# A change to a kernel

A Trainium2 kernel in raw Bass. Each change is traced through the code before it is run; then its result is given, and at the end why.

## The inputs

From the reference program:

~~~python
kernel_name = 'mk_xattn_ffn_d4_seqx_r8_d6fe4b'
~~~

The reference program's inputs, by name, type and shape:

~~~text
x: float32 [16, 56, 128]
ctx_1024: float32 [16, 1500, 128]
mask_BxS2_bk0: bool [16, 1500]
L0_xattn_Wq: float32 [128, 128]
L0_ffn_Wg: float32 [128, 8]
L0_ffn_bg: float32 [8]
L0_ffn_W1: float32 [8, 128, 512]
L0_ffn_b1: float32 [8, 512]
L0_ffn_W2: float32 [8, 512, 128]
L0_ffn_b2: float32 [8, 128]
L1_xattn_Wq1: float32 [128, 128]
L1_xattn_Wk1: float32 [128, 128]
L1_xattn_Wv1: float32 [128, 128]
L1_xattn_Wq2: float32 [128, 128]
L1_xattn_Wk2: float32 [128, 128]
L1_xattn_Wv2: float32 [128, 128]
L1_xattn_fc1_w: float32 [128, 128]
L1_xattn_fc1_b: float32 [128]
L1_xattn_fc2_w: float32 [128, 128]
L1_xattn_fc2_b: float32 [128]
L1_xattn_ln1_g: float32 [128]
L1_xattn_ln1_b: float32 [128]
L1_xattn_ln2_g: float32 [128]
L1_xattn_ln2_b: float32 [128]
L1_xattn_ln3_g: float32 [128]
L1_xattn_ln3_b: float32 [128]
L1_ffn_w_gate: float32 [384, 128]
L1_ffn_w_up: float32 [384, 128]
L1_ffn_w_down: float32 [128, 384]
L2_xattn_Wq: float32 [128, 1024]
L2_xattn_bq: float32 [1024]
L2_xattn_Wv: float32 [128, 1024]
L2_xattn_bv: float32 [1024]
L2_xattn_Wfc: float32 [1152, 128]
L2_xattn_bfc: float32 [128]
L2_xattn_gamma: float32 [128]
L2_xattn_beta: float32 [128]
L2_ffn_Win: float32 [128, 64]
L2_ffn_bin_: float32 [64]
L2_ffn_W1: float32 [64, 16]
L2_ffn_b1: float32 [64, 16]
L2_ffn_W2: float32 [64, 16]
L2_ffn_b2: float32 [64]
L2_ffn_Wout: float32 [64, 128]
L2_ffn_bout: float32 [128]
L3_xattn_W_Q: float32 [128, 128]
L3_xattn_b_Q: float32 [128]
L3_xattn_W_K: float32 [128, 128]
L3_xattn_b_K: float32 [128]
L3_xattn_W_V: float32 [128, 128]
L3_xattn_b_V: float32 [128]
L3_xattn_W_O: float32 [128, 128]
L3_xattn_b_O: float32 [128]
L3_ffn_router_w: float32 [128, 8]
L3_ffn_w1: float32 [8, 128, 512]
L3_ffn_b1: float32 [8, 512]
L3_ffn_w2: float32 [8, 512, 128]
L3_ffn_b2: float32 [8, 128]
L3_ffn_gamma: float32 [8, 128]
L3_ffn_beta: float32 [8, 128]
~~~

## The kernel

This version passes the check below. Parts that the changes do not touch are left out, as marked.

~~~python
from contextlib import ExitStack
import numpy as np
import concourse.bass as bass
from concourse import mybir
F32 = mybir.dt.float32
F32R = mybir.dt.float32r
I32 = mybir.dt.int32
U8 = mybir.dt.uint8
ALU = mybir.AluOpType
ACT = mybir.ActivationFunctionType
X_AXIS = mybir.AxisListType.X
XY_AXES = mybir.AxisListType.XY
BATCH, TOK, D = 16, 56, 128
PAIRS = BATCH // 2
HALF = 64
KEYS = 1500
CHUNK = 125
CHUNKS = KEYS // CHUNK
EVEN = CHUNK // 16 * 16
BANKS = 3
BANK_KEYS = KEYS // BANKS
# ... lines 22 to 25 left out
EXPERTS, FF = 8, 512
FCHUNKS = FF // 128
FFN1 = 384
GCHUNKS = FFN1 // 128
QBLOCK = 32
# ... lines 31 to 33 left out
HALF_TOK = BATCH // 2 * TOK
SETS = 4
SET_ROWS = HEADS // SETS * TOK
VCOLS = 9
PART = CHUNKS // 2
# ... lines 39 to 43 left out
class Chain:
    def __init__(self, eng, sem):
        self.eng, self.sem, self.n, self.base = eng, sem, 0, 0
    def __call__(self, ins):
        self.n += 1
        ins.then_inc(self.sem, 1)
        self.eng.wait_ge(self.sem, self.base + self.n)
# ... lines 51 to 59 left out
def run_steps(eng, total, lag, unroll, step, peeled=0):
# ... lines 61 to 72 left out
class Stack:
# ... lines 74 to 76 left out
    def sem(self, ctx, name):
        sem = ctx.enter_context(self.nc.semaphore(f"{self.stage}_{name}"))
        if self.stage != "all":
            self.used.append(sem.num)
        return sem
# ... lines 82 to 91 left out
            def _(g):
                for run in runs:
                    g.sem_clear(range(run[0], run[-1] + 1))
    def sb(self, ctx, name, shape, dt=F32):
        return ctx.enter_context(self.nc.sbuf_tensor(f"{self.stage}_{name}", shape, dt))
# ... lines 97 to 105 left out
    chain(v.scalar_tensor_tensor(out=out, in0=tt, scalar=2.25, in1=out, op0=ALU.add, op1=ALU.mult))
    chain(v.tensor_tensor(y2, out, out, ALU.mult))
    chain(v.tensor_tensor(tt, y2, far, ALU.mult))
    chain(v.scalar_tensor_tensor(out=y2, in0=tt, scalar=5.0 / 3.0, in1=tt, op0=ALU.add, op1=ALU.mult))
    chain(v.scalar_tensor_tensor(out=out, in0=y2, scalar=1.25, in1=out, op0=ALU.add, op1=ALU.mult))
def layer_norm(v, chain, dst, src, w, eps, ready=None):
# ... lines 112 to 128 left out
class Kernel(Stack):
    def norm_scratch(self, ctx):
        return (self.sb(ctx, "stats", [128, PAIRS, 6]), self.sb(ctx, "mv", [128, PAIRS, 2]),
                self.sb(ctx, "rstd", [128, PAIRS]), self.sb(ctx, "nwork", [128, 5, PAIRS]))
    def setup(self):
        nc, t = self.nc, self.t
        self.stage = "init"
# ... lines 136 to 142 left out
            def _(v):
                chain = Chain(v, step)
                v.memset(ident[:, :], 0.0)
                v.memset(blockm[:, :], NEG)
                v.memset(valid[:, :], 0.0)
                v.memset(pick[:, :], 0.0)
                v.memset(ones[:, :], 1.0)
                v.memset(rowmask[:, :], 1.0)
                chain(v.memset(X[:, :, :], 0.0))
                v.memset(blockm[0:HALF, 0:HALF], 0.0)
                v.memset(blockm[HALF:128, HALF:128], 0.0)
                v.memset(valid[0:HALF, 0:TOK], 1.0)
                v.memset(valid[HALF:128, HALF:HALF + TOK], 1.0)
                v.memset(pick[0:1, 0:HALF], 1.0)
                v.memset(pick[HALF:HALF + 1, HALF:128], 1.0).then_inc(zeroed, 1)
            @block.gpsimd
            def _(g):
                chain = Chain(g, marked)
                g.iota(kidx[:, :], [[1, HALF]], base=0, channel_multiplier=0,
                       allow_small_or_imprecise_dtypes=True)
                chain(g.iota(e_idx[:, :, :], [[0, PAIRS], [1, EXPERTS]], base=-EXPERTS, channel_multiplier=0,
                             allow_small_or_imprecise_dtypes=True))
                g.wait_ge(zeroed, 1)
                chain(g.affine_select(out=ident[:, :], in_=ident[:, :], compare_op=ALU.not_equal, fill=1.0,
                                      base=0, pattern=[[-1, 128]], channel_multiplier=1))
                chain(g.affine_select(out=blockm[:, :], in_=blockm[:, :], compare_op=ALU.is_ge, fill=NEG,
                                      base=0, pattern=[[-1, 128]], channel_multiplier=1))
                for p in (0, HALF):
                    chain(g.affine_select(out=rowmask[p:p + HALF, :], in_=rowmask[p:p + HALF, :],
                                          compare_op=ALU.is_ge, fill=0.0, base=TOK - 1, pattern=[[0, 1]],
                                          channel_multiplier=-1))
            @block.sync
            def _(sp):
                xv = t["x"].rearrange("(t two) q d -> two q t d", two=2)
                sp.wait_ge(zeroed, 1)
                for par in range(2):
                    sp.dma_start(X[HALF * par:HALF * par + TOK, :, :], xv[par]).then_inc(x_in, 16)
                sp.wait_ge(x_in, 32)
    def local_attention(self, stage, self_keys, load_ahead=None):
        nc, t = self.nc, self.t
        self.stage = stage
        X, XN, ident, blockm, PS = self.X, self.XN, self.ident, self.blockm, self.PS
        scale = 1.0 / np.sqrt(8.0) if self_keys else 1.0 / np.sqrt(float(D))
        with ExitStack() as ctx:
            XT = self.sb(ctx, "XT", [128, PAIRS, 128])
# ... lines 188 to 197 left out
            red = self.sb(ctx, "red", [128, 4, PAIRS])
# ... lines 199 to 340 left out
    def moe(self, stage, final, ahead=(), home=None):
        nc, t = self.nc, self.t
        self.stage = stage
        X, XN, ident, PS = self.X, self.XN, self.ident, self.PS
        W1, W2 = (t["L3_ffn_w1"], t["L3_ffn_w2"]) if final else (t["L0_ffn_W1"], t["L0_ffn_W2"])
        B1 = t["b1T3"] if final else t["b1T0"]
        with ExitStack() as ctx:
            XT = self.sb(ctx, "XT", [128, PAIRS, 128])
            HT = self.sb(ctx, "HT", [128, FCHUNKS, PAIRS, 2, HALF])
            w1 = [self.sb(ctx, f"w1_{s}", [128, FF]) for s in range(2)]
            if home is None:
                home = self.sb(ctx, "home", [128, 4 * FF + 2 * PAIRS * 128], F32R)
            w1h, w1l = ([home[:, FF * (2 * x + s):FF * (2 * x + s) + FF] for s in range(2)] for x in range(2))
            XTh, XTl = (home[:, 4 * FF + PAIRS * 128 * x:4 * FF + PAIRS * 128 * (x + 1)].rearrange(
                "p (t m) -> p t m", m=128) for x in range(2))
            w2 = [self.sb(ctx, f"w2_{s}", [128, FCHUNKS, D]) for s in range(2)]
            b1 = self.sb(ctx, "b1", [128, EXPERTS, FCHUNKS])
            wg = self.sb(ctx, "wg", [128, EXPERTS])
            if not final:
                bg = self.sb(ctx, "bg", [128, EXPERTS])
            add = self.sb(ctx, "add", [EXPERTS, D])
            G = self.sb(ctx, "G", [128, PAIRS, EXPERTS])
            GT = self.sb(ctx, "GT", [EXPERTS, PAIRS, 128])
            lg = self.sb(ctx, "lg", [128, 6, PAIRS, EXPERTS])
            red = self.sb(ctx, "red", [128, 6, PAIRS])
            ln = self.norm_scratch(ctx)
# ... lines 367 to 376 left out
            w_slot = [self.sem(ctx, f"w_slot{s}") for s in range(2)]
            w_used = [self.sem(ctx, f"w_used{s}") for s in range(2)]
            w1_high, w1_split = ([self.sem(ctx, f"{n}{s}") for s in range(2)] for n in ("w1_high", "w1_split"))
            xth_in, xtl_in = self.sem(ctx, "xth_in"), self.sem(ctx, "xtl_in")
            h_ps, h_in = self.sem(ctx, "h_ps"), [self.sem(ctx, f"h_in{k}") for k in range(4)]
            y_ps = [self.sem(ctx, f"y_ps{s}") for s in range(2)]
            y_used = [self.sem(ctx, f"y_used{s}") for s in range(2)]
            xb_in = [self.sem(ctx, f"xb_in{s}") for s in range(2)]
            block = ctx.enter_context(nc.Block())
            flat = lambda a: a[:, :, :].rearrange("p t m -> p (t m)")
            SETUP_DMAS = 5 if final else 4
            @block.sync
            def _(sp):
# ... lines 390 to 399 left out
                bulk = list(ahead)
# ... lines 401 to 417 left out
            def _(pe):
# ... lines 419 to 442 left out
                def experts(i):
                    for s in range(2):
# ... lines 445 to 449 left out
                        for half in range(2):
                            for c in range(FCHUNKS):
                                wait_for(pe, h_in[c], 4 * i + (2 * s + half))
                                high, low = (x[:, 4 * half:4 * half + 4, :].rearrange(
                                    "p t (a q) -> p (t a) q", a=2)[:, :, 0:TOK] for x in (XTh, XTl))
                                cols, h = slice(128 * c, 128 * c + 128), PS[:, c, 0:HALF_TOK]
                                pe.matmul(h, w1h[s][:, cols], high, start=True, stop=False)
                                pe.matmul(h, w1h[s][:, cols], low, start=False, stop=False)
                                pe.matmul(h, w1l[s][:, cols], high, start=False, stop=True).then_inc(h_ps, 1)
# ... lines 459 to 462 left out
                        wait_for(pe, y_used[s], i)
                        for half in range(2):
                            for c in range(FCHUNKS):
                                pe.wait_ge(h_in[c], 4 * i + 2 * s + half + 1)
# ... lines 467 to 472 left out
                            mm.then_inc(y_ps[s], 1)
                        pe.wait_ge(y_ps[s], 2 * i + 2)
# ... lines 475 to 479 left out
            def _(act):
                for k in range(2):
                    act.wait_ge(xt_ps, k + 1)
                    act.copy(flat(XT)[:, 512 * k:512 * k + 512], PS[:, k, :]).then_inc(xt_in, 1)
                for k in range(2):
                    act.copy(flat(XTh)[:, 512 * k:512 * k + 512], PS[:, k, :]).then_inc(xth_in, 1)
                act.wait_ge(l_ready, 1)
                act.activation(lg[:, 4, :, :], lg[:, 5, :, :], ACT.Exp).then_inc(p_ready, 1)
                act.wait_ge(h_zero, 1)
                act.wait_ge(w_in, 16 * SETUP_DMAS)
                def experts(i):
                    for s in range(2):
                        for half in range(2):
                            if half == 0:
                                wait_for(act, w_used[1 - s], i + s)
                            for c in range(FCHUNKS):
                                act.wait_ge(h_ps, 16 * i + 8 * s + 4 * half + c + 1)
                                settle(act, self.passed)
                                act.activation(
                                    HT[:, c, 4 * half:4 * half + 4, :, 0:TOK].rearrange("p t a q -> p (t a) q"),
                                    PS[:, c, 0:HALF_TOK].rearrange("p (t q) -> p t q", q=TOK), ACT.Gelu,
                                    bias=b1[:, bass.ds(2 * i + s, 1), c]).then_inc(h_in[c], 1)
                        if isinstance(i, int) and s == 0:
                            for k in range(2):
                                act.wait_ge(gt_ps, k + 1)
                                act.copy(GT[:, 4 * k:4 * k + 4, :].rearrange("p t m -> p (t m)"),
                                         PS[0:EXPERTS, 6 + k, :]).then_inc(gt_in, 1)
                expert_pairs(act, experts)
            @block.gpsimd
            def _(g):
                g.memset(HT[:, :, :, :, TOK:HALF], 0.0).then_inc(h_zero, 1)
                def split_w1(i, s):
                    g.wait_ge(w_slot[s], 32 * i + 32)
                    wait_for(g, w_used[s], i)
                    settle(g, self.passed)
                    g.tensor_copy(w1h[s][:, :], w1[s][:, :]).then_inc(w1_high[s], 1)
# ... lines 516 to 518 left out
                if final:
                    def pair(i):
                        for s in range(2):
                            split_w1(i, s)
                            if isinstance(i, int) and s == 0:
                                g.wait_ge(w_in, 16 * SETUP_DMAS)
                                g.wait_ge(xn_ready, 2)
                            wait_for(g, y_used[s], i)
# ... lines 527 to 536 left out
            def _(v):
                chain = Chain(v, step)
                layer_norm(v, chain, XN, X, ln, 1e-5, xn_ready)
                for k in range(2):
                    v.wait_ge(xth_in, k + 1)
                    v.tensor_tensor(flat(XTl)[:, 512 * k:512 * k + 512], PS[:, k, :],
                                    flat(XTh)[:, 512 * k:512 * k + 512], ALU.subtract).then_inc(xtl_in, 1)
                v.wait_ge(lg_ps, 1)
# ... lines 545 to 548 left out
                v.sem_inc(g_ready, 1)
# ... lines 550 to 552 left out
                def experts(i):
                    for s in range(2):
# ... lines 555 to 557 left out
                        if first:
                            chain.base -= extra
                            v.wait_ge(add_ps, 2)
# ... lines 561 to 563 left out
                            v.sem_inc(g_in, 1)
                            chain.base, chain.n = chain.base + extra, 0
                        Y = PS[:, 4 + 2 * s:6 + 2 * s, :].rearrange("p a (j m) -> p (a j) m", m=128)
                        v.wait_ge(y_ps[s], 2 * i + 2)
                        if final:
                            v.wait_ge(xb_in[s], i + 1)
                            stats, mv, rstd, work = ln
                            chain(v.tensor_tensor(R[:, :, :], Y, XB[s][:, :, :], ALU.add))
                            v.sem_inc(y_used[s], 1)
# ... lines 573 to 579 left out
                            rsqrt(v, chain, rstd[:, :], mv[:, :, 1], 1e-6, [work[:, k, :] for k in range(5)])
                            chain(v.tensor_tensor(gscale[:, :], rstd[:, :],
                                                  G[:, :, bass.ds(2 * i + s, 1)].rearrange("p t a -> p (t a)"),
                                                  ALU.mult))
                            for p in range(PAIRS):
                                last = v.tensor_scalar(R[:, p, :], R[:, p, :], mv[:, p, 0:1],
                                                       gscale[:, p:p + 1], ALU.subtract, ALU.mult)
                            chain(last)
                            chain(v.tensor_tensor(
                                R[:, :, :], R[:, :, :],
                                gamma[:, bass.ds(2 * i + s, 1), :].to_broadcast([128, PAIRS, D]), ALU.mult))
                            chain(v.tensor_tensor(X[:, :, :], X[:, :, :], R[:, :, :], ALU.add))
                        else:
                            for p in range(PAIRS):
                                last = v.scalar_tensor_tensor(
                                    out=X[:, p, :], in0=Y[:, p, :], scalar=G[:, p, bass.ds(2 * i + s, 1)],
                                    in1=X[:, p, :], op0=ALU.mult, op1=ALU.add)
                            chain(last)
# ... lines 598 to 603 stand in the diff
        L, cand, best, L2, P, less = (lg[:, k, :, :] for k in range(6))
        if bias is None:
            chain(v.tensor_copy(L, logits))
        else:
            chain(v.tensor_tensor(L, logits, bias[:, :].unsqueeze(1).to_broadcast(shape), ALU.add))
        chain(v.tensor_reduce(red[:, 0, :], L, X_AXIS, ALU.max))
        v.tensor_tensor(less, L, wide(red[:, 0, :]), ALU.subtract).then_inc(l_ready, 1)
        for k, (src, hit) in enumerate(((L, best), (L2, cand))):
            if k:
                chain(v.tensor_reduce(red[:, 0, :], src, X_AXIS, ALU.max))
            chain(v.tensor_tensor(cand, src, wide(red[:, 0, :]), ALU.is_equal))
            chain(v.tensor_tensor(cand, cand, self.e_idx[:, :, :], ALU.mult))
            chain(v.tensor_reduce(red[:, 1 + k, :], cand, X_AXIS, ALU.min))
            chain(v.tensor_tensor(hit, self.e_idx[:, :, :], wide(red[:, 1 + k, :]), ALU.is_equal))
            if not k:
                chain(v.scalar_tensor_tensor(out=L2.rearrange("p t e -> p (t e)"),
                                             in0=hit.rearrange("p t e -> p (t e)"), scalar=NEG,
                                             in1=L.rearrange("p t e -> p (t e)"), op0=ALU.mult, op1=ALU.add))
        chain(v.tensor_tensor(best, best, cand, ALU.add))
        v.wait_ge(p_ready, 1)
        chain(v.tensor_tensor(G[:, :, :], P, best, ALU.mult))
        chain(v.tensor_reduce(red[:, 3, :], G[:, :, :] if final else P, X_AXIS, ALU.add))
        chain(v.reciprocal(red[:, 4, :], red[:, 3, :]))
        chain(v.tensor_tensor(G[:, :, :], G[:, :, :], wide(red[:, 4, :]), ALU.mult))
    def layer_one(self, l2):
        t = self.t
        self.stage = "l1"
        with ExitStack() as whole:
            WQ = self.sb(whole, "WQ", [128, 3 * FFN1])
            ctx = whole.enter_context(ExitStack())
# ... lines 634 to 638 left out
            w_in, ffn_in = self.sem(ctx, "w_in"), self.sem(ctx, "ffn_in")
            def load_ahead(sp):
                for k, src in enumerate((t["Wq2T"], t["Wk2T"], t["L1_xattn_Wv2"], t["L1_xattn_fc1_w"],
                                         t["L1_xattn_fc2_w"])):
                    sp.dma_start(w[:, k, :], src).then_inc(w_in, 16)
                sp.dma_start(col[:, :], t["L1_xattn_fc1_b"].unsqueeze(1)).then_inc(w_in, 16)
                sp.dma_start(row[:, :], t["L1_xattn_fc2_b"].partition_broadcast(128)).then_inc(w_in, 16)
# ... lines 646 to 657 left out
    def cross_attention(self, w, col, row, gb, w_in, W, WQ, ffn_in, l2):
        nc, t = self.nc, self.t
        self.stage = "l1c"
        X, XN, ident, PS = self.X, self.XN, self.ident, self.PS
        scale = 1.0 / float(np.sqrt(8.0))
        with ExitStack() as ctx:
            XT = self.sb(ctx, "XT", [128, PAIRS, 128])
# ... lines 665 to 668 left out
            P = l2.P
# ... lines 670 to 673 left out
            ln = self.norm_scratch(ctx)
            COUNT, LENGTH, TOP, BIAS, SUM, INV = range(6)
            (fold_ps, fold_in, xt_ps, xt_in, qt_ps, qt_in, xr_in, e_ps, cnt_in, len_ps, len_in,
             pad_in, top_in, p_in, pt_ps, pt_in, o_ps, o_in, step, ot_ps, ot_in, z_ps,
             n2_ready, h_ps, h_in, y_ps) = (self.sem(ctx, n) for n in (
# ... lines 679 to 683 left out
            flat = lambda a: a[:, :, :].rearrange("p t m -> p (t m)")
            @block.sync
            def _(sp):
                for n in range(SLOTS, PAIRS):
                    sp.wait_ge(e_ps, n - SLOTS + 1)
                    self.load_features(sp, l2, n)
                    sp.wait_ge(o_ps, n - SLOTS + 1)
                    self.load_keys(sp, l2, n)
                sp.wait_ge(o_ps, PAIRS - 1)
                self.load_head_weights(sp, l2)
            @block.gpsimd
            def _(g):
                g.iota(kidx[:, :], [[1, KEYS]], base=0, channel_multiplier=0,
                       allow_small_or_imprecise_dtypes=True).then_inc(kidx_in, 1)
                g.wait_ge(w_in, 16 * 11)
                g.wait_ge(n2_ready, 1)
                g.tensor_tensor(XR[:, :, :], XN[:, :, :], row[:, :].unsqueeze(1).to_broadcast([128, PAIRS, D]),
                                ALU.add).then_inc(xr_in, 1)
            @block.tensor
            def _(pe):
                pe.wait_ge(w_in, 16 * 11)
                pe.matmul(PS[:, 7, 0:128], w[:, 0, :], w[:, 1, :], start=True, stop=True).then_inc(fold_ps, 1)
                for k in range(2):
                    for j in range(4):
                        mm = pe.transpose(PS[:, k, 128 * j:128 * j + 128], XN[:, 4 * k + j, :], ident[:, :])
                    mm.then_inc(xt_ps, 1)
                pe.wait_ge(fold_in, 1)
                for k in range(2):
                    pe.wait_ge(xt_in, k + 1)
# ... lines 713 to 715 left out
                def one(n, u, known):
                    if live(known, 0, PAIRS):
                        pe.wait_ge(l2.feat_in[n % SLOTS], n // SLOTS * 32 + 32)
# ... lines 719 to 727 left out
                    if live(known, 1, PAIRS):
                        pe.wait_ge(p_in, n)
                        for b in range(BANKS):
                            for j in range(4):
                                at = CHUNK * (4 * b + j)
# ... lines 733 to 741 left out
                    if live(known, 1, PAIRS):
                        pe.wait_ge(pt_in, 3 * n)
                        pe.wait_ge(l2.keys_in[(n - 1) % SLOTS], (n - 1) // SLOTS * 64 + 64)
# ... lines 745 to 780 left out
            def _(act):
# ... lines 782 to 811 left out
                for k in range(2):
                    act.wait_ge(h_ps, k + 1)
                    act.activation(flat(QT)[:, 512 * k:512 * k + 512], PS[:, 6 + k, :], ACT.Relu,
                                   bias=col[:, 0:1]).then_inc(h_in, 1)
# ... lines 816 to 870 left out
    def dequantised_weights(self, v, chain, W, WQ, wmax):
        wb = W[:, :].rearrange("p (n k) -> p n k", k=QBLOCK)
        wq = WQ[:, :].rearrange("p (n k) -> p n k", k=QBLOCK)
        wide = lambda r: r.unsqueeze(2).to_broadcast([128, 3 * FFN1 // QBLOCK, QBLOCK])
# ... lines 875 to 881 left out
        self.stage = "all"
        b = Buffers()
        b.raw_in, b.w_in = self.sem(ctx, "raw_in"), self.sem(ctx, "w2_in")
        b.feat_in, b.keys_in = ([self.sem(ctx, f"{n}{s}") for s in range(SLOTS)] for n in ("feat_in", "keys_in"))
        self.stage = "l2"
        b.QP = self.sb(ctx, "QP", [128, BATCH * ROWS])
        b.CH = self.sb(ctx, "CH", [128, HEADS, D])
# ... lines 889 to 891 left out
        b.both = both = self.sb(ctx, "cTs", [128, 2 * KEYS + 2 * HEADS * D], F32R)
        b.P = [self.sb(ctx, f"P{s}", [128, KEYS]) for s in range(2)]
        b.XT = self.sb(ctx, "XT", [128, PAIRS, 128])
# ... lines 895 to 898 left out
    def head_weights(self, ctx, b):
        self.stage = "l2"
# ... lines 901 to 906 left out
        piece = lambda a, i, n: a[:, n * i:n * i + n]
# ... lines 908 to 913 left out
        b.bias, b.bo = self.sb(ctx, "bias", [HEADS // 2, 2, 128]), self.sb(ctx, "bo", [128, 1])
    def load_head_weights(self, sp, b):
        t = self.t
        for k, src in (("wqT", t["WqT2"]), ("wvT", t["WvT2"]), ("wo", t["L2_xattn_Wfc"][0:HEADS * 64])):
# ... lines 918 to 939 left out
    def quantised_ffn(self, WQ, l2):
        nc, t = self.nc, self.t
        self.stage = "l1q"
        X, XN, ident, PS = self.X, self.XN, self.ident, self.PS
        with ExitStack() as ctx:
            XT = self.sb(ctx, "XT", [128, 2, HALF_TOK])
# ... lines 946 to 951 left out
            red = self.sb(ctx, "red", [128, 5])
            sc = self.sb(ctx, "sc", [128, 5, 2])
            ln = self.norm_scratch(ctx)
# ... lines 955 to 964 left out
            half = lambda a, g: a[:, :, g, :]
# ... lines 966 to 968 left out
            def _(sp):
                self.load_context(sp, l2, 0)
            @block.gpsimd
            def _(g):
                g.memset(BD[:, :, :], 0.0)
                g.memset(minus[:, :], -ROUND).then_inc(blank, 1)
# ... lines 975 to 1191 left out
        self.stage = "l2"
# ... lines 1193 to 1206 left out
        self.stage = "l2fold"
        X, XN, ident, PS = self.X, self.XN, self.ident, self.PS
        scale = 1.0 / float(np.sqrt(64.0))
        with ExitStack() as ctx:
            XTh, XTl = (self.sb(ctx, n, [128, PAIRS, 128], F32R) for n in ("XTh", "XTl"))
# ... lines 1212 to 1239 left out
            def _(act):
                act.wait_ge(b.raw_in, 32)
                act.copy(b.cTh[:, 0, :], b.cT[:, :]).then_inc(b.high_in, 1)
                act.copy(b.cc[:, 0, :, 0, :], b.c[:, :].rearrange("k (c d) -> k c d", d=D)).then_inc(b.high_in, 1)
                for k in range(2):
                    act.wait_ge(xt_ps, k + 1)
                    act.copy(flat(XTh)[:, 512 * k:512 * k + 512], PS[:, 2 + k, :]).then_inc(xt_in, 1)
                    act.copy(flat(b.XT)[:, 512 * k:512 * k + 512], PS[:, 2 + k, :]).then_inc(xt_in, 1)
                for n in range(0, 2 * HEADS, 2):
                    act.wait_ge(q_ps, n + 1)
                    dst, src = queries(n)
                    act.activation(dst, src, ACT.Identity, bias=b.cq[:, n // 2:n // 2 + 1], scale=scale
                                   ).then_inc(q_in, 1)
            @block.gpsimd
            def _(g):
                g.wait_ge(xn_ready, 2)
                g.wait_ge(b.high_in, 2)
                raw = b.c[:, :].rearrange("k (c d) -> k c d", d=D)
                for k in range(2):
                    half = slice(k * (KEYS // 2), (k + 1) * (KEYS // 2))
                    g.tensor_tensor(b.cTl[:, 0, half], b.cT[:, half], b.cTh[:, 0, half], ALU.subtract
                                    ).then_inc(b.split, 1)
                for k in range(2):
                    some = slice(k * (CHUNKS // 2), (k + 1) * (CHUNKS // 2))
                    g.tensor_tensor(b.cc[:, 0, some, 1, :], raw[:, some, :], b.cc[:, 0, some, 0, :], ALU.subtract
                                    ).then_inc(b.split, 1)
            @block.vector
            def _(v):
                chain = Chain(v, step)
                layer_norm(v, chain, XN, X, ln, 1e-5, xn_ready)
                for k in range(2):
                    v.wait_ge(xt_in, 2 * k + 2)
                    v.tensor_tensor(flat(XTl)[:, 512 * k:512 * k + 512], PS[:, 2 + k, :],
                                    flat(XTh)[:, 512 * k:512 * k + 512], ALU.subtract).then_inc(xtl_in, 1)
                for n in range(1, 2 * HEADS, 2):
                    v.wait_ge(q_ps, n + 1)
                    dst, src = queries(n)
                    v.tensor_scalar(dst, src, scale, b.cq[:, n // 2:n // 2 + 1], ALU.mult, ALU.add
                                    ).then_inc(ql_in, 1)
    def attend(self, b):
        nc, t = self.nc, self.t
        self.stage = "l2att"
        QP, QH, QL, cT, c, cTh, cTl, cc, P = b.QP, b.QH, b.QL, b.cT, b.c, b.cTh, b.cTl, b.cc, b.P
        raw_in, high_in, split = b.raw_in, b.high_in, b.split
        load_context = lambda sp, n: self.load_context(sp, b, n)
        ident, PS = self.ident, self.PS
        with ExitStack() as ctx:
            PT = self.sb(ctx, "PT", [CHUNK, CHUNKS, 4, 2, 128], F32R)
            PLACE = (0, 1, 2, 3, 0, 1, 2, 3, 1, 0, 2, 1, 3, 2)
# ... lines 1289 to 1299 left out
            UNROLL = 2 * BT
# ... lines 1301 to 1306 left out
            def piece(u):
                r = (u - 3) % BT
                if r == BT - 1:
                    return 3, 1, range(CHUNKS)
                return (3, 2, range(CHUNKS // 2)) if r % 2 == 0 else (4, 2, range(CHUNKS // 2, CHUNKS))
# ... lines 1312 to 1314 left out
            def _(sp):
                def load(n, u, known):
                    if known is None or 1 <= known < BATCH:
                        sp.wait_ge(split, 4 * n)
                        load_context(sp, n)
                run_steps(sp, BATCH, 2, 2, load)
# ... lines 1321 to 1496 left out
    def combine_halves(self, b, heads, tokens):
        nc, t = self.nc, self.t
        self.stage = "l2m"
        CH, cout, wx = b.CH, b.cout, b.wx
        X, XN, ident, PS = self.X, self.XN, self.ident, self.PS
        JJ, HP = INNER // 2, PAIRS // 2
# ... lines 1503 to 1505 left out
            XT = self.sb(ctx, "XT", [128, PAIRS * 128])
            win = self.sb(ctx, "win", [128, 2, M2])
            bin_ = self.sb(ctx, "bin", [128, 1])
            cols = self.sb(ctx, "cols", [128, 3, JJ])
# ... lines 1510 to 1528 left out
            def _(sp):
                for k, name in ((1, "beta"), (0, "gamma")):
                    sp.dma_start(gb[:, k, :], t["L2_xattn_" + name].partition_broadcast(128)).then_inc(gb_in, 16)
                for par in range(2):
                    rows = slice(M2 * par, M2 * par + M2)
                    sp.dma_start(win[:, par, :], t["L2_ffn_Win"]).then_inc(w_in, 16)
                    sp.dma_start(bin_[rows, :], t["L2_ffn_bin_"].unsqueeze(1)).then_inc(w_in, 16)
                    sp.dma_start(wout[rows, :], t["L2_ffn_Wout"]).then_inc(w_in, 16)
                    for k, name in enumerate(("W1", "b1", "W2")):
                        sp.dma_start(cols[rows, k, :], t[f"L2_ffn_{name}_halves"][par]).then_inc(w_in, 16)
                sp.dma_start(b2[:, :], t["L2_ffn_b2"].unsqueeze(1)).then_inc(w_in, 16)
                sp.dma_start(bout[:, :], t["L2_ffn_bout"].unsqueeze(1)).then_inc(w_in, 16)
            @block.gpsimd
            def _(g):
                g.wait_ge(gb_in, 32)
                g.tensor_tensor(X[:, :, :], X[:, :, :], gb[:, 1, :].unsqueeze(1).to_broadcast([128, PAIRS, D]),
                                ALU.add).then_inc(xb_in, 1)
# ... lines 1546 to 1579 left out
                def outputs(k):
                    pe.wait_ge(yt_in, k + 1)
                    turned(2 * k, lambda j: YT[:, 512 * k + 128 * j:512 * k + 128 * j + 128], y_ps)
# ... lines 1583 to 1611 left out
                def outputs(k):
                    act.wait_ge(yt_ps, k + 1)
                    act.activation(YT[:, cols_of(k)], PS[:, 6 - 5 * k, :], ACT.Identity, bias=ccol[:, 0:1]
                                   ).then_inc(yt_in, 1)
# ... lines 1616 to 1678 left out
        self.stage = "l3"
# ... lines 1680 to 1686 left out
    def attend_sets(self, OC, cout, WOS, wos_in):
        nc, t = self.nc, self.t
        self.stage = "l3att"
        X, XN, ident, PS = self.X, self.XN, self.ident, self.PS
        scale = 1.0 / float(np.sqrt(8.0))
        GROUPS = BATCH * SETS
        LAG, UNROLL = 5, 2 * SETS
# ... lines 1694 to 1696 left out
        with ExitStack() as ctx:
# ... lines 1698 to 1713 left out
            XT = self.sb(early, "XT", [128, PAIRS, 128])
# ... lines 1715 to 1803 left out
            def _(pe):
# ... lines 1805 to 1825 left out
                def one(n, u, known):
# ... lines 1827 to 1830 left out
                    def rows(places):
                        s = u // SETS
                        for p in places:
                            half, i = p // BANKS, p % BANKS
# ... lines 1835 to 1856 left out
                    def turned(part):
# ... lines 1858 to 1862 left out
                        for k in range(PART):
# ... lines 1864 to 1868 left out
                            at = CHUNK * (PART * part + k)
# ... lines 1870 to 1936 left out
            def values_out(act, b, s, i, bank):
                src = PS[0:CHUNK, bank, :].rearrange("p (x j) -> p x j", j=8)
# ... lines 1939 to 1941 left out
            def _(act):
# ... lines 1943 to 1957 left out
                def one(n, u, known):
# ... lines 1959 to 1967 left out
                    def outputs():
                        a = (u - 2) % SETS
                        act.wait_ge(o_ps, n - 1)
                        act.copy(OC[:, bass.ds((n - 2) // SETS, 1), a, :], PS[:, 6 + u % 2, 0:TOK].unsqueeze(1)
                                 ).then_inc(o_in, 1)
# ... lines 1973 to 2041 left out
            def _(v):
                chain = Chain(v, step)
                def low_keys(b, s, i, bank):
                    at = slice(BANK_KEYS * i, BANK_KEYS * i + BANK_KEYS)
                    v.wait_ge(kh_in, b * BANKS + i + 1)
                    v.scalar_tensor_tensor(out=kl[s][:, at], in0=PS[:, bank, 0:BANK_KEYS], scalar=bk[:, 0:1],
                                           in1=kh[s][:, at], op0=ALU.add, op1=ALU.subtract).then_inc(kl_in, 1)
# ... lines 2049 to 2051 left out
                v.tensor_copy(somew[:, :], some[:, 1:2].to_broadcast([BATCH, 128])).then_inc(some_in, 1)
# ... lines 2053 to 2058 left out
                v.tensor_scalar(fcol[:, :], PS[:, 0, 0:BATCH], scale, None, ALU.mult).then_inc(fcol_in, 1)
# ... lines 2060 to 2074 left out
                def one(n, u, known):
                    b, g = n // SETS, u % SETS
                    now = live(known, 0, GROUPS)
                    def tops(places):
                        for p in places:
                            half, i = p // BANKS, p % BANKS
# ... lines 2081 to 2096 left out
                    half = {SETS - 1: 0, 0: 1}.get(g)
                    if half is not None and live(known, 2 * SETS - 1 + half, GROUPS):
                        v.wait_ge(den_in, (n - half) // SETS)
# ... lines 2100 to 2105 left out
                    if now:
# ... lines 2107 to 2113 left out
                        v.tensor_tensor(negs[:, u % 2, :, 2], negm[:, u % 2, :], negs[:, u % 2, :, 1],
                                        ALU.subtract).then_inc(negs_in, 1)
                run_steps(v, GROUPS, LAG, UNROLL, one, peeled=1)
    def join_sets(self, OC, cout, WOS):
        nc = self.nc
        self.stage = "l3comb"
        X, ident, PS = self.X, self.ident, self.PS
        with ExitStack() as ctx:
            ZT = self.sb(ctx, "ZT", [128, BATCH, HALF])
            zeroed, zt_ps, zt_in, z_ps, step = (
                self.sem(ctx, n) for n in ("zeroed", "zt_ps", "zt_in", "z_ps", "step"))
            block = ctx.enter_context(nc.Block())
            @block.gpsimd
            def _(g):
                g.memset(ZT[:, :, TOK:HALF], 0.0).then_inc(zeroed, 1)
            @block.tensor
            def _(pe):
                for h in range(2):
                    for g in range(SETS):
                        mm = pe.matmul(PS[:, 4 + h, 0:HALF_TOK], WOS[:, g, :], OC[:, 8 * h:8 * h + 8, g, :],
                                       start=(g == 0), stop=(g == SETS - 1))
                    mm.then_inc(zt_ps, 1)
                pe.wait_ge(zeroed, 1)
                for h in range(2):
                    pe.wait_ge(zt_in, h + 1)
                    for j in range(4):
                        mm = pe.transpose(PS[:, 6 + h, 128 * j:128 * j + 128],
                                          ZT[:, 8 * h + 2 * j:8 * h + 2 * j + 2, :].rearrange("p a q -> p (a q)"),
                                          ident[:, :])
                    mm.then_inc(z_ps, 1)
            @block.scalar
            def _(act):
                for h in range(2):
                    act.wait_ge(zt_ps, h + 1)
                    act.activation(ZT[:, 8 * h:8 * h + 8, 0:TOK],
                                   PS[:, 4 + h, 0:HALF_TOK].rearrange("p (b q) -> p b q", q=TOK), ACT.Identity,
                                   bias=cout[:, 0:1]).then_inc(zt_in, 1)
            @block.vector
            def _(v):
                for h in range(2):
                    v.wait_ge(z_ps, h + 1)
                    at = X[:, 4 * h:4 * h + 4, :]
                    v.tensor_tensor(at, PS[:, 6 + h, :].rearrange("p (j m) -> p j m", m=128), at, ALU.add
                                    ).then_inc(step, 1)
                v.wait_ge(step, 2)
    def store(self):
        nc = self.nc
        self.stage = "store"
        with ExitStack() as ctx:
            stored = self.sem(ctx, "stored")
            block = ctx.enter_context(nc.Block())
            @block.sync
            def _(sp):
                ov = self.out.rearrange("(t two) q d -> two q t d", two=2)
                for par in range(2):
                    sp.dma_start(ov[par], self.X[HALF * par:HALF * par + TOK, :, :]).then_inc(stored, 16)
                sp.wait_ge(stored, 32)
def xattn_ffn_layers(nc, t, out):
    k = Kernel(nc, t, out)
    with ExitStack() as ctx:
        k.stage = "all"
        k.passed = k.sem(ctx, "passed")
        k.X, k.XN = k.sb(ctx, "X", [128, PAIRS, D]), k.sb(ctx, "XN", [128, PAIRS, D])
        k.ident, k.blockm, k.valid, k.pick, k.ones = (
            k.sb(ctx, n, [128, 128]) for n in ("ident", "blockm", "valid", "pick", "ones"))
        k.rowmask, k.kidx = k.sb(ctx, "rowmask", [128, 1]), k.sb(ctx, "kidx", [128, HALF])
        k.e_idx = k.sb(ctx, "e_idx", [128, PAIRS, EXPERTS])
        k.PS = ctx.enter_context(nc.psum_tensor("PS", [128, 8, 512], F32))
        k.setup()
        k.local_attention("l0a", False)
        with ExitStack() as whole:
            l2 = k.head_buffers(whole)
            with ExitStack() as early:
                k.head_weights(early, l2)
                ahead = []
# ... lines 2189 to 2195 stand in the diff
        k.clear_used()
        k.small_head_attention()
        k.moe("l3f", True)
        k.store()
def arrange(inputs):
    a = {k: np.ascontiguousarray(v) for k, v in inputs.items() if k != "mask_BxS2_bk0"}
    a["mask"] = np.ascontiguousarray(inputs["mask_BxS2_bk0"])
    def turned(name, axes=(1, 0)):
        return np.ascontiguousarray(np.transpose(a[name], axes))
    a["ctxT"] = turned("ctx_1024", (0, 2, 1))
    a["WqT0"] = turned("L0_xattn_Wq")
    a["Wq1T"], a["Wk1T"] = turned("L1_xattn_Wq1"), turned("L1_xattn_Wk1")
    a["Wq2T"], a["Wk2T"] = turned("L1_xattn_Wq2"), turned("L1_xattn_Wk2")
    a["WqT2"], a["WvT2"] = turned("L2_xattn_Wq"), turned("L2_xattn_Wv")
    a["WqT3"], a["WkT3"], a["WvT3"] = (turned(f"L3_xattn_W_{x}") for x in "QKV")
    a["WoT2"] = np.ascontiguousarray(a["L2_xattn_Wfc"][0:HEADS * 64].T)
    a["WoT3"] = turned("L3_xattn_W_O")
    for name in ("W1", "b1", "W2"):
        a[f"L2_ffn_{name}_halves"] = np.ascontiguousarray(
            np.transpose(a[f"L2_ffn_{name}"].reshape(M2, INNER // 2, 2), (2, 0, 1)))
    for n, name in ((0, "L0_ffn_b1"), (3, "L3_ffn_b1")):
        a[f"b1T{n}"] = np.ascontiguousarray(
            np.transpose(a[name].reshape(EXPERTS, FCHUNKS, 128), (2, 0, 1)))
    return a
def kernel(**inputs):
# ... lines 2221 to 2224 left out
    t = {k[3:]: nc.dram_tensor(k, v.shape, mybir.dt.from_np(v.dtype), kind="ExternalInput").ap()
# ... lines 2226 to 2230 left out
~~~

## The check

Each version is built for the chip and then run in the instruction-level simulator with its race detector on. The run must end, and the outputs must be finite and agree with the reference within bounds. A version can fail by a data race, a semaphore race, a deadlock, NaN or inf, wrong values, a read of memory that it has not written, or a refusal by the build. The simulator fills memory that was never written with NaN and refuses most reads of bytes that still belong to an earlier tile.

## Change 1, to the kernel above

~~~diff
--- before.py
+++ after.py
@@ -598,6 +598,241 @@
                             v.sem_inc(y_used[s], 1)
                         assert chain.n == per_expert, chain.n
                 expert_pairs(v, experts)
+    def first_experts(self, ahead, l2):
+        nc, t = self.nc, self.t
+        self.stage = "l0f"
+        X, XN, ident, PS = self.X, self.XN, self.ident, self.PS
+        RING = 6
+        with ExitStack() as ctx:
+            XT = self.sb(ctx, "XT", [128, PAIRS, 128])
+            acc = XT[:, :, :].rearrange("p t (a q) -> p (t a) q", a=2)
+            piece = lambda at, n: l2.both[:, at:at + n]
+            w1h, w1l, w2h, w2l = ([piece(FF * (2 * x + s), FF) for s in range(2)] for x in range(4))
+            XTh, XTl = (piece(8 * FF + PAIRS * 128 * x, PAIRS * 128).rearrange("p (t m) -> p t m", m=128)
+                        for x in range(2))
+            hf = [l2.P[i // 3][:, HALF_TOK * (i % 3):HALF_TOK * (i % 3) + HALF_TOK] for i in range(RING)]
+            hh, hl = (self.sb(ctx, n, [128, 2, FCHUNKS, HALF_TOK], F32R) for n in ("hh", "hl"))
+            w1 = [self.sb(ctx, f"w1_{s}", [128, FF]) for s in range(2)]
+            w2 = [self.sb(ctx, f"w2_{s}", [128, FCHUNKS, D]) for s in range(2)]
+            GB = [self.sb(ctx, f"GB{s}", [128, BATCH, TOK]) for s in range(2)]
+            GT = l2.XT[0:EXPERTS, :, :].rearrange("p t m -> p (t m)")[:, 0:BATCH * TOK]
+            tmp = l2.CH[:, :, :].rearrange("p h d -> p (h d)")[:, KEYS:KEYS + HALF_TOK]
+            b1 = self.sb(ctx, "b1", [128, EXPERTS, FCHUNKS])
+            wg, bg = self.sb(ctx, "wg", [128, EXPERTS]), self.sb(ctx, "bg", [128, EXPERTS])
+            add = self.sb(ctx, "add", [EXPERTS, D])
+            G = self.sb(ctx, "G", [128, PAIRS, EXPERTS])
+            lg = self.sb(ctx, "lg", [128, 6, PAIRS, EXPERTS])
+            red = self.sb(ctx, "red", [128, 6, PAIRS])
+            ln = self.norm_scratch(ctx)
+            (w_in, xn_ready, xt_ps, xt_in, xth_in, xtl_in, lg_ps, l_ready, p_ready, g_ready, gt_ps, gt_in, add_ps,
+             h_ps, h_in, hh_in, hl_in, y_ps, y_used, sum_in, x_ps, step) = (self.sem(ctx, n) for n in (
+                 "w_in", "xn_ready", "xt_ps", "xt_in", "xth_in", "xtl_in", "lg_ps", "l_ready", "p_ready", "g_ready",
+                 "gt_ps", "gt_in", "add_ps", "h_ps", "h_in", "hh_in", "hl_in", "y_ps", "y_used", "sum_in", "x_ps",
+                 "step"))
+            w_slot = [self.sem(ctx, f"w_slot{s}") for s in range(2)]
+            w_high, w_split = ([self.sem(ctx, f"{n}{s}") for s in range(2)] for n in ("w_high", "w_split"))
+            gb_in = [self.sem(ctx, f"gb_in{s}") for s in range(2)]
+            gt_out = self.sem(ctx, "gt_out")
+            spread = nc.dram_tensor("l0f_gates", (EXPERTS, BATCH * TOK), F32).ap()
+            block = ctx.enter_context(nc.Block())
+            flat = lambda a: a.rearrange("p t m -> p (t m)")
+            tokens = lambda a, half: a[:, 4 * half:4 * half + 4, :].rearrange("p t (a q) -> p (t a) q", a=2)[
+                :, :, 0:TOK]
+            group = lambda e, half, c: 2 * FCHUNKS * e + FCHUNKS * half + c
+            @block.sync
+            def _(sp):
+                bulk = list(ahead)
+                def weights(e):
+                    s = e % 2
+                    if e >= 2:
+                        sp.wait_ge(w_split[s], e // 2 * 2)
+                    sp.dma_start(w1[s][:, :], t["L0_ffn_W1"][e]).then_inc(w_slot[s], 16)
+                    sp.dma_start(w2[s][:, :, :], t["L0_ffn_W2"][e].rearrange("(c f) d -> f c d", f=128)
+                                 ).then_inc(w_slot[s], 16)
+                def gates_spread(e):
+                    if e == 0:
+                        sp.wait_ge(gt_in, 2)
+                        sp.dma_start(spread, GT).then_inc(gt_out, 16)
+                        sp.wait_ge(gt_out, 16)
+                    if e >= 2:
+                        sp.wait_ge(y_used, 2 * e - 2)
+                    sp.dma_start(GB[e % 2][:, :, :].rearrange("p b q -> p (b q)"),
+                                 spread[e].partition_broadcast(128)).then_inc(gb_in[e % 2], 16)
+                weights(0)
+                sp.dma_start(b1[:, :, :], t["b1T0"]).then_inc(w_in, 16)
+                sp.dma_start(wg[:, :], t["L0_ffn_Wg"]).then_inc(w_in, 16)
+                sp.dma_start(add[:, :], t["L0_ffn_b2"]).then_inc(w_in, 16)
+                sp.dma_start(bg[:, :], t["L0_ffn_bg"].partition_broadcast(128)).then_inc(w_in, 16)
+                weights(1)
+                gates_spread(0)
+                gates_spread(1)
+                for e in range(2, EXPERTS):
+                    weights(e)
+                    gates_spread(e)
+                    bulk.pop(0)(sp)
+                while bulk:
+                    bulk.pop(0)(sp)
+            @block.tensor
+            def _(pe):
+                pe.wait_ge(w_in, 64)
+                for k in range(2):
+                    pe.wait_ge(xn_ready, k + 1)
+                    for j in range(4):
+                        mm = pe.transpose(PS[:, k, 128 * j:128 * j + 128], XN[:, 4 * k + j, :], ident[:, :])
+                    mm.then_inc(xt_ps, 1)
+                pe.wait_ge(xt_in, 2)
+                for p in range(PAIRS):
+                    mm = pe.matmul(PS[:, 6, 8 * p:8 * p + 8], XT[:, p, :], wg[:, :], start=True, stop=True)
+                mm.then_inc(lg_ps, 1)
+                def hidden(e):
+                    s = e % 2
+                    pe.wait_ge(w_split[s], e // 2 * 2 + 1)
+                    if e == 0:
+                        pe.wait_ge(xtl_in, 2)
+                    for half in range(2):
+                        for c in range(FCHUNKS):
+                            i = group(e, half, c)
+                            if i >= FCHUNKS:
+                                pe.wait_ge(h_in, i - FCHUNKS + 1)
+                            cols, h = slice(128 * c, 128 * c + 128), PS[:, c, 0:HALF_TOK]
+                            pe.matmul(h, w1h[s][:, cols], tokens(XTh, half), start=True, stop=False)
+                            pe.matmul(h, w1h[s][:, cols], tokens(XTl, half), start=False, stop=False)
+                            pe.matmul(h, w1l[s][:, cols], tokens(XTh, half), start=False, stop=True
+                                      ).then_inc(h_ps, 1)
+                def outputs(e):
+                    s = e % 2
+                    pe.wait_ge(w_split[s], e // 2 * 2 + 2)
+                    for half in range(2):
+                        if e >= 2:
+                            pe.wait_ge(y_used, 2 * e - 4 + half + 1)
+                        elif e == 1:
+                            pe.wait_ge(sum_in, half + 1)
+                        y = PS[:, 4 + 2 * s + half, 0:HALF_TOK]
+                        for c in range(FCHUNKS):
+                            pe.wait_ge(hl_in, group(e, half, c) + 1)
+                            cols = slice(128 * c, 128 * c + 128)
+                            pe.matmul(y, w2h[s][:, cols], hh[:, half, c, :], start=(c == 0), stop=False)
+                            pe.matmul(y, w2h[s][:, cols], hl[:, half, c, :], start=False, stop=False)
+                            mm = pe.matmul(y, w2l[s][:, cols], hh[:, half, c, :], start=False,
+                                           stop=(c == FCHUNKS - 1))
+                        mm.then_inc(y_ps, 1)
+                for e in range(EXPERTS):
+                    hidden(e)
+                    if e == 0:
+                        pe.wait_ge(g_ready, 1)
+                        for k in range(2):
+                            for j in range(4):
+                                mm = pe.transpose(PS[0:EXPERTS, 6 + k, 128 * j:128 * j + 128], G[:, 4 * k + j, :],
+                                                  ident[:, :])
+                            mm.then_inc(gt_ps, 1)
+                    outputs(e)
+                    if e == 0:
+                        pe.wait_ge(gt_in, 2)
+                        for k in range(2):
+                            pe.matmul(PS[:, 6 + k, 0:HALF_TOK], add[:, :], GT[:, HALF_TOK * k:HALF_TOK * k + HALF_TOK],
+                                      start=True, stop=True).then_inc(add_ps, 1)
+                for k in range(2):
+                    pe.wait_ge(sum_in, 2 * EXPERTS + k + 1)
+                    for j in range(4):
+                        mm = pe.transpose(PS[:, k, 128 * j:128 * j + 128], XT[:, 4 * k + j, :], ident[:, :])
+                    mm.then_inc(x_ps, 1)
+            @block.scalar
+            def _(act):
+                for k in range(2):
+                    act.wait_ge(xt_ps, k + 1)
+                    act.copy(flat(XT)[:, 512 * k:512 * k + 512], PS[:, k, :]).then_inc(xt_in, 1)
+                for k in range(2):
+                    act.copy(flat(XTh)[:, 512 * k:512 * k + 512], PS[:, k, :]).then_inc(xth_in, 1)
+                act.wait_ge(l_ready, 1)
+                act.activation(lg[:, 4, :, :], lg[:, 5, :, :], ACT.Exp).then_inc(p_ready, 1)
+                act.wait_ge(w_in, 64)
+                def raw(i):
+                    e, half, c = i // (2 * FCHUNKS), i // FCHUNKS % 2, i % FCHUNKS
+                    act.wait_ge(h_ps, i + 1)
+                    if i >= RING:
+                        act.wait_ge(hl_in, i - RING + 1)
+                    act.activation(hf[i % RING], PS[:, c, 0:HALF_TOK], ACT.Gelu, bias=b1[:, e, c:c + 1]
+                                   ).then_inc(h_in, 1)
+                def high(i):
+                    e, half, c = i // (2 * FCHUNKS), i // FCHUNKS % 2, i % FCHUNKS
+                    if e:
+                        act.wait_ge(y_ps, 2 * e - 2 + half + 1)
+                    act.wait_ge(h_in, i + 1)
+                    act.copy(hh[:, half, c, :], hf[i % RING]).then_inc(hh_in, 1)
+                for i in range(2 * FCHUNKS * EXPERTS):
+                    raw(i)
+                    if i % FCHUNKS:
+                        high(i - 1)
+                    if i % FCHUNKS == FCHUNKS - 1:
+                        high(i)
+                    if i == 2 * FCHUNKS - 1:
+                        for k in range(2):
+                            act.wait_ge(gt_ps, k + 1)
+                            act.copy(GT[:, HALF_TOK * k:HALF_TOK * k + HALF_TOK].rearrange("p (b q) -> p b q", q=TOK),
+                                     PS[0:EXPERTS, 6 + k, :].rearrange("p (b q) -> p b q", q=HALF)[:, :, 0:TOK]
+                                     ).then_inc(gt_in, 1)
+            @block.gpsimd
+            def _(g):
+                def split(s, n, src, high, low):
+                    g.tensor_copy(high, src).then_inc(w_high[s], 1)
+                    g.wait_ge(w_high[s], n)
+                    g.tensor_tensor(low, src, high, ALU.subtract).then_inc(w_split[s], 1)
+                    g.wait_ge(w_split[s], n)
+                for e in range(EXPERTS):
+                    s = e % 2
+                    g.wait_ge(w_slot[s], e // 2 * 32 + 32)
+                    if e >= 2:
+                        g.wait_ge(y_ps, 2 * e - 2)
+                    split(s, e // 2 * 2 + 1, w1[s][:, :], w1h[s], w1l[s])
+                    split(s, e // 2 * 2 + 2, w2[s][:, :, :].rearrange("f c d -> f (c d)"), w2h[s], w2l[s])
+            @block.vector
+            def _(v):
+                chain = Chain(v, step)
+                layer_norm(v, chain, XN, X, ln, 1e-5, xn_ready)
+                for k in range(2):
+                    v.wait_ge(xth_in, k + 1)
+                    v.tensor_tensor(flat(XTl)[:, 512 * k:512 * k + 512], PS[:, k, :],
+                                    flat(XTh)[:, 512 * k:512 * k + 512], ALU.subtract).then_inc(xtl_in, 1)
+                v.wait_ge(lg_ps, 1)
+                v.wait_ge(w_in, 64)
+                self.gates(v, chain, PS[:, 6, 0:64].rearrange("p (t e) -> p t e", e=EXPERTS), lg, red, G,
+                           l_ready, p_ready, False, bg)
+                v.sem_inc(g_ready, 1)
+                halves = lambda half: acc[:, 8 * half:8 * half + 8, 0:TOK]
+                wide = lambda a: a.rearrange("p (b q) -> p b q", q=TOK)
+                def low(i):
+                    half, c = i // FCHUNKS % 2, i % FCHUNKS
+                    v.wait_ge(hh_in, i + 1)
+                    v.tensor_tensor(hl[:, half, c, :], hf[i % RING], hh[:, half, c, :], ALU.subtract
+                                    ).then_inc(hl_in, 1)
+                def weighed(e, half):
+                    n = 2 * e + half
+                    if half == 0:
+                        v.wait_ge(gb_in[e % 2], e // 2 * 16 + 16)
+                    v.wait_ge(y_ps, n + 1)
+                    v.tensor_tensor(wide(tmp), wide(PS[:, 4 + 2 * (e % 2) + half, 0:HALF_TOK]),
+                                    GB[e % 2][:, 8 * half:8 * half + 8, :], ALU.mult).then_inc(y_used, 1)
+                    v.wait_ge(y_used, n + 1)
+                    v.tensor_tensor(halves(half), halves(half), wide(tmp), ALU.add).then_inc(sum_in, 1)
+                    v.wait_ge(sum_in, n + 3)
+                for e in range(EXPERTS):
+                    for half in range(2):
+                        if e:
+                            weighed(e - 1, half)
+                        for c in range(FCHUNKS):
+                            low(group(e, half, c))
+                    if e == 0:
+                        chain(v.memset(acc[:, :, TOK:HALF], 0.0))
+                        for half in range(2):
+                            v.wait_ge(add_ps, half + 1)
+                            v.tensor_copy(halves(half), wide(PS[:, 6 + half, 0:HALF_TOK])).then_inc(sum_in, 1)
+                        v.wait_ge(sum_in, 2)
+                for half in range(2):
+                    weighed(EXPERTS - 1, half)
+                for half in range(2):
+                    v.wait_ge(x_ps, half + 1)
+                    at = X[:, 4 * half:4 * half + 4, :]
+                    chain(v.tensor_tensor(at, PS[:, half, :].rearrange("p (j m) -> p j m", m=128), at, ALU.add))
     def gates(self, v, chain, logits, lg, red, G, l_ready, p_ready, final, bias):
         shape = [128, PAIRS, EXPERTS]
         wide = lambda r: r.unsqueeze(2).to_broadcast(shape)
@@ -2189,7 +2424,7 @@
                 for n in range(SLOTS):
                     ahead.append(lambda sp, n=n: k.load_features(sp, l2, n))
                     ahead.append(lambda sp, n=n: k.load_keys(sp, l2, n))
-                k.moe("l0f", False, ahead, l2.both)
+                k.first_experts(ahead, l2)
                 k.layer_one(l2)
             k.clear_used()
             k.head_attention(l2)
~~~

### Trace

1. Hunk one adds `first_experts`.
   - SBUF views: `w1h/w1l/w2h/w2l`, `XTh`, `XTl` in `l2.both`; `hf` (ring of 6) in `l2.P`; `GT` in `l2.XT`; `tmp` in `l2.CH`; `acc` over `XT`. New tiles: `hh`, `hl`, `GB`.
   - DRAM scratch `spread`.
   - PSUM: banks 0-3 hidden, 4-7 outputs, 6 logits, 6/7 gate transposes and bias sums, 0/1 for first and last transposes.
   - Queues: SP loads, PE matmuls, ACT Gelu and high parts, Pool weight splits, DVE low parts and sums.
   - Hunk two replaces `k.moe("l0f", ...)` by `k.first_experts(ahead, l2)`.

2. Extents. `w2l[1]` ends at 512*8 = 4096 and `XTl` at 4096+2048 = 6144. `l2.both` has 3000 + 256*HEADS columns. `tmp` ends at 1948 and CH has 128*HEADS. Both need HEADS of at least 16. The definition is left out. D = 128 with `j=8` head slices and scale 1/sqrt(8) points to 16, giving 7096 and 2048. `hf` ends at 3*448 = 1344 of 1500, and `GT` uses 896 of 1024. New tiles add roughly 28672 + 7168 bytes and drop HT's 16384 and GT's 4096; the total cannot be formed.

3. Weights. `weights(e)` adds 32 to `w_slot[s]`, and Pool waits `e // 2 * 32 + 32`: 32 for e=0, 96 for e=4, 128 for e=7. Both DMAs have fully landed at each threshold. Each split gives one high and one low increment, n = 1, 2 for e=0 and 7, 8 for e=6. The wait between copy and subtraction covers the cross-instruction read. SP reuses `w1/w2` at e=2 only after `w_split[0]` reaches 2, so both raw reads are complete.

4. Can Pool overwrite `w1h[s]` under PE? At e=2 it waits `y_ps` 2, which is outputs(0) complete; at e=7 it waits 12, outputs(5) complete. PE completes in order, so hidden of that expert is finished too. PE waits `w_split[s]` 1 for hidden(0) and 2 for outputs(0). This closes.

5. Opening phase. PE fills banks 0 and 1; ACT copies each to `XT`, then to `XTh`. DVE waits `xth_in` before reading the bank. ACT may be in bank 1 while DVE reads bank 0, never the same bank. hidden(0) waits `xtl_in` 2 before writing banks 0-3. Logits sit in bank 6; DVE raises `g_ready` only after the chained gate operations, and PE transposes into 6 and 7 after that.

6. Hidden ring. hidden at group i waits `h_in` i-3, so the Gelu of i-4 has left bank c. i=4 waits 1, i=35 waits 32, i=63 waits 60. ACT's raw(6) waits `hl_in` 1, meaning low(0) has read slot 0; low(0) itself waited `hh_in`, so high(0) had read it. raw(63) waits 58, group 57, the same slot 3. ACT emits high(i-1) after raw(i), plus high(i) at each fourth group, so raw(6) waits only on a high part already issued.

7. `hh/hl` reuse. high(8) waits `y_ps` 1, outputs(0) half 0 complete; high(12) waits 2; high(60) waits 14, outputs(6) half 1. DVE's `hl` write follows `hh_in`, so it inherits that order. PE waits `hl_in` group+1 before both parts, and `hl_in` implies the matching `hh_in`.

8. Gates. G transposes yield pair-major columns with 64 slots per batch; ACT takes 0:56 into `GT`, order b = 2*pair + a. This matches `tokens` and `halves`. SP waits `gt_in` 2, stores `spread`, waits `gt_out` 16, and then loads `GB`. That closes DRAM write to read. The GB reload at e=2 waits `y_used` 2, expert 0's products; at e=7 it waits 12, expert 5's. DVE waits `gb_in[e%2]` 16, 32, 48, 64.

9. Output banks. outputs(0) uses 4, 5. PE then waits `gt_in` 2, so ACT is out of 6 and 7, and writes the bias sums. DVE copies them after `add_ps`. outputs(1) waits `sum_in` 1 then 2 before rewriting 6, 7. outputs(2) half 0 waits `y_used` 1, half 1 waits 2; outputs(7) waits 11 and 12, expert 5's two products. No two engines share a bank here.

10. Accumulation. weighed n waits `y_used` n+1 before reading `tmp`, then `sum_in` n+3: two initial copies plus n+1. n=0 gives 3, n=15 gives 18. `acc` aliases `XT`; DVE writes it after `lg_ps`, when PE's only earlier readers have finished. Pads are cleared through `chain`. Final transposes wait 17 and 18. For bank 0, PE had already waited for `hl_in` 64 in outputs(7), so group 60's Gelu has left the bank. DVE adds after `x_ps`; the residual stays in X.

11. Deadlock? First trip: DVE finishes gates (ACT does Exp first), then low 0-7. ACT after raw(7), high(6), high(7) waits `gt_ps`; PE issues it after hidden(0) and `g_ready`. PE outputs(0) waits `hl_in` 8 and the gate matmul waits `gt_in`; both are reachable. Middle, e=3: DVE runs weighed(2, half) before low; it needs outputs(2), whose `hl_in` up to 24 came in DVE's previous trip. GB(2) needs `y_used` 2, also earlier. SP's weights(4) comes after gates_spread(3), needing `y_used` 4 from expert 1 in DVE trip 2. No cycle, and the last trip has the same shape.

12. Ahead loads. `bulk.pop(0)` runs six times, and the list has two entries per slot, so SLOTS must be at least 3; the definition is left out. Do those loads hit `CH`, `P` or `l2.XT`? Their destinations are left out as well. `tmp` starting at KEYS leaves the first 1500 columns of CH free, which fits a slot living there, but nothing printed shows an overlap.

13. Operands. Pool touches only SBUF. Each DVE instruction takes one PSUM input at most. Matmul outputs are 448 fp32, under the 512 of one bank that the Trainium skill's PSUM page allows. `flat` now calls `a.rearrange` directly on the tile `XT`, where old code indexed first. Whether a handle accepts that is unprinted builder behaviour, so it stays a risk only.

14. Weighing. The printed counts all close. The riskiest new access is the sixfold ring in `l2.P` shared by ACT and DVE, closed by `act.wait_ge(hl_in, i - RING + 1)`. Remaining doubt is over space, unseen slot placement and the handle's `rearrange`. The forecast is a pass.

Verdict before the run: it passes the check (chance of passing: 71 in 100).

### Result

The version passed the check. It also gave the right result on a Trainium2 chip.

## Why change 1 passed

A near version deadlocked:

~~~text
DeadlockException: Deadlock detected!
simulate(): machine quiescent with 22 timeline(s) still parked — deadlock:
  The program has branches, so an instruction said to be still to come may never run.
  Core 0: PE is stuck at I-923 (Matmult, kernel.py:737): l0f_sum_in (Sem156) is 18 and must be >= 19. Everything found on this core that adds to it ha
~~~

From that version to this one:

~~~diff
--- before.py
+++ after.py
@@ -733,5 +733,5 @@
                                       start=True, stop=True).then_inc(add_ps, 1)
                 for k in range(2):
-                    pe.wait_ge(sum_in, 2 * EXPERTS + 2 + k + 1)
+                    pe.wait_ge(sum_in, 2 * EXPERTS + k + 1)
                     for j in range(4):
                         mm = pe.transpose(PS[:, k, 128 * j:128 * j + 128], XT[:, 4 * k + j, :], ident[:, :])
~~~

The tightest place is the end of the PE queue. The last transposes read `XT`, which holds the sum `acc`, so they need every add and no more. The code fixes the count. DVE raises `sum_in` twice with the bias copies `v.tensor_copy(halves(half), ...)`. Each `weighed` then raises it once: 2 * 8 = 16 times, 18 in all. `weighed(7, 0)` brings 17 and `weighed(7, 1)` brings 18, as `v.wait_ge(sum_in, n + 3)` shows with n = 14 and 15. `pe.wait_ge(sum_in, 2 * EXPERTS + k + 1)` asks for 17, then 18: exactly the add that finishes each half.

The near version has `2 * EXPERTS + 2 + k + 1`, which asks for 19 at k = 0. The two bias copies are then counted a second time. Its message says just that: PE stuck, `l0f_sum_in` "is 18 and must be >= 19". DVE has no further increment to give, and itself waits for `x_ps`, which PE raises only after those transposes.

Other risks close too. The six-slot ring in `l2.P` is held by `act.wait_ge(hl_in, i - RING + 1)`, and output banks by `y_used` or, for expert 1, `sum_in`. The check and the chip run both passed.

The trace in hindsight. Step 10 decided it: it counts two initial copies plus n+1, 18 at n=15, against final waits of 17 and 18. The recounts in steps 3 to 9 and 11 agree with the code.

Step 2 is false in "Both need HEADS of at least 16". `l2.both` needs 6144 columns from 3000 + 256*HEADS, so 13 is enough; only `CH`, with 1948 columns from 128*HEADS, needs 16.

Steps 2 and 12 rested on left-out lines: HEADS, the space total, SLOTS and the load destinations. Step 13 left open whether a tile handle accepts `rearrange`. The pass settles that the build accepts the space, the views and the handle, that six pops succeed, and that the simulator found no fault from the loads.

To carry over. When a semaphore counts both initial writes and loop additions, total every increment and match each final wait to the write that completes the data it guards; a wait above the total hangs.
